# A change to a kernel

A Trainium2 kernel in raw Bass. Each change is traced through the code before it is run; then its result is given, and at the end why.

## The inputs

The reference program's inputs, by name, type and shape:

~~~text
x: float32 [32, 256, 128]
adj: float32 [256, 256]
L0_gnn_Wg0: float32 [128, 128]
L0_gnn_bg0: float32 [128]
L0_gnn_Wg1: float32 [128, 128]
L0_gnn_bg1: float32 [128]
L0_gnn_Wih: float32 [4, 512, 128]
L0_gnn_Whh: float32 [4, 512, 128]
L0_gnn_bih: float32 [4, 512]
L0_gnn_bhh: float32 [4, 512]
L1_gnn_W: float32 [128, 384]
~~~

## The kernel

This version passes the check below. Parts that the changes do not touch are left out, as marked.

~~~python
from contextlib import ExitStack
import concourse.bass as bass
from concourse import mybir
from concourse.alu_op_type import AluOpType as ALU
F32 = mybir.dt.float32
F32R = mybir.dt.float32r
BF16 = mybir.dt.bfloat16
ACT = mybir.ActivationFunctionType
AX = mybir.AxisListType
P = 128
MASKED = -1.0e30
EPS = 1e-05
def wait(eng, sem, value):
    if isinstance(value, int) and value <= 0:
        return
    eng.wait_ge(sem, value)
def graph_kernel(nc, x, adj, Wg0, bg0, Wg1, bg1, Wih, Whh, bih, bhh, Wqkv, out):
    B, T, D = x.shape
    SKIPS, G4, _ = Wih.shape
    GATES = G4 // P
    TOK = B * T
    UNIT = 512
    UNITS = TOK // UNIT
    BU = UNIT // T
    C = T // P
    CH = TOK // P
    HEADS = 4
    HD = D // HEADS
    SCALE = float(HD) ** -0.5
    assert D == P and T == 256 and GATES == 4 and SKIPS == 4
    x_v = x.rearrange("b (c p) d -> p (b c) d", p=P)
    out_v = out.rearrange("b (c p) d -> p (b c) d", p=P)
    with ExitStack() as top:
        def sb(name, shape, dt, ctx=top):
            return ctx.enter_context(nc.sbuf_tensor(name, shape, dt))
        def sem(name, ctx=top):
            return ctx.enter_context(nc.semaphore(name))
        res = sb("res", [P, CH, D], F32)
        h_hi = sb("h_hi", [P, TOK], F32R)
        h_lo = sb("h_lo", [P, TOK], F32R)
        ident = sb("ident", [P, P], F32)
# ... lines 42 to 45 left out
        head_rows = sb("head_rows", [P, HEADS], F32)
# ... lines 47 to 53 left out
        with ExitStack() as st:
# ... lines 55 to 68 left out
            bias = sb("bias", [P, SKIPS * GATES], F32, st)
# ... lines 70 to 86 left out
            bank = st.enter_context(nc.psum_tensor("bank", [P, 8, UNIT], F32))
# ... lines 88 to 131 left out
            UNITS_OF = {1: TOK // UNIT, 2: TOK // 2 // UNIT, 3: B // BATCHES4, 4: TOK // 4 // UNIT}
            WIN3 = T // 3
            N_OF = {1: UNIT, 2: UNIT, 3: BATCHES4 * WIN3, 4: UNIT}
            ITERS = {p: UNITS_OF[p] // 2 for p in UNITS_OF}
            GATES_OF = {p: 3 + 4 * (p - 1) for p in UNITS_OF}
            GATE_BASE = {p: sum(ITERS[q] * GATES_OF[q] for q in range(1, p)) for p in UNITS_OF}
            STEP_BASE = {p: sum(ITERS[q] * q for q in range(1, p)) for p in UNITS_OF}
            LATER_BASE = {p: sum(ITERS[q] * (q - 1) for q in range(1, p)) for p in UNITS_OF}
            ORDER0 = [2, 0, 3]
            ORDER = [2, 0, 1, 3]
# ... lines 142 to 153 left out
            def gates_before(p, seq, t):
                return GATE_BASE[p] + seq * GATES_OF[p] + (0 if t == 0 else 3 + 4 * (t - 1))
# ... lines 156 to 184 left out
            def _(sp):
                per = CH // len(x_loaded)
                sp.dma_start(adj_nat[:], adj.rearrange("(c p) s -> p c s", p=P)).then_inc(adj_loaded, 16)
                sp.dma_start(res[:, 0:per, :], x_v[:, 0:per, :]).then_inc(x_loaded[0], 16)
                sp.dma_start(w_nat[:, 0], Wih.rearrange("l (g r) k -> r l g k", r=P)).then_inc(wih_loaded, 16)
                sp.dma_start(w_nat[:, 1], Whh.rearrange("l (g r) k -> r l g k", r=P)).then_inc(whh_loaded, 16)
                for k in range(1, len(x_loaded)):
                    sp.dma_start(res[:, k * per:(k + 1) * per, :],
                                 x_v[:, k * per:(k + 1) * per, :]).then_inc(x_loaded[k], 16)
                sp.dma_start(wqkv[:], Wqkv).then_inc(wqkv_loaded, 16)
                sp.wait_ge(wqkv_loaded, 16)
            @block.gpsimd
            def _(pool):
                pool.memset(ident[:], 0.0).then_inc(ident_made, 1)
                pool.memset(head_rows[:], 1.0).then_inc(rows_made, 1)
                pool.wait_ge(ident_made, 1)
                pool.affine_select(out=ident[:], in_=ident[:], compare_op=ALU.not_equal, fill=1.0, base=0,
                                   pattern=[[-1, P]], channel_multiplier=1).then_inc(ident_made, 1)
                pool.wait_ge(rows_made, 1)
                pool.affine_select(out=head_rows[:], in_=head_rows[:], compare_op=ALU.is_ge, fill=0.0, base=0,
                                   pattern=[[-HD, HEADS]], channel_multiplier=1).then_inc(rows_made, 1)
                pool.wait_ge(rows_made, 2)
                pool.affine_select(out=head_rows[:], in_=head_rows[:], compare_op=ALU.is_ge, fill=0.0, base=HD - 1,
                                   pattern=[[HD, HEADS]], channel_multiplier=-1).then_inc(rows_made, 1)
                def split_x(n, slot):
                    if not there(n):
                        return
                    pool.wait_ge(s_xh, n + 1)
                    wait(pool, s_ax, n - 1)
                    pool.tensor_tensor(x_lo[:, slot], res[:, bass.ds(n * BU * C, BU * C), :],
                                       x_hi[:, slot].bitcast(F32), ALU.subtract).then_inc(s_xl, 1)
                def split_hw(n, slot):
                    if not there(n):
                        return
                    pool.wait_ge(s_hwh, n + 1)
                    wait(pool, s_h2p, n - 1)
                    pool.tensor_tensor(hw_lo[:, slot], hw[:, slot], hw_hi[:, slot].bitcast(F32),
                                       ALU.subtract).then_inc(s_hwl, 1)
                def graph_round(r, slot):
                    split_x(r + 2, slot)
                    split_hw(r, slot)
                split_x(0, 0)
                split_x(1, 1)
                graph_rounds(pool, graph_round)
                def step(p, seq, slot, t):
                    n = steps_before(p, seq, t)
                    unit = seq * 2 + slot
                    pool.wait_ge(hi_done[slot], n + 1)
                    full = cut(hid[:, slot], p)
                    if t == p - 1:
                        dst, hi = tokens(h_lo, p, unit, t), tokens(h_hi, p, unit, t)
                    else:
                        dst, hi = cut(hid_lo[:, slot], p), cut(hid_hi[:, slot], p)
                    pool.tensor_tensor(dst, full, hi.bitcast(F32), ALU.subtract).then_inc(lo_done[slot], 1)
                lstm_steps(pool, step)
# ... lines 240 to 513 left out
        with ExitStack() as st:
            hsum = sb("hsum", [P, 2, UNIT], F32, st)
            stats = sb("stats", [P, 2, BU * C, 6], F32, st)
            moments = sb("moments", [P, 2, BU * C, 2], F32, st)
            neg_mean = sb("neg_mean", [P, CH], F32, st)
            var = sb("var", [P, CH], F32, st)
            std = sb("std", [P, CH], F32, st)
            quot = sb("quot", [P, CH], F32, st)
            rstd = sb("rstd", [P, CH], F32, st)
            shift = sb("shift", [P, CH], F32, st)
            y_in = sb("y_in", [P, 2, C, D], F32, st)
            yT = sb("yT", [P, 2, T], F32, st)
            qk_hi = sb("qk_hi", [P, 2, 2 * T], F32R, st)
            qk_lo = sb("qk_lo", [P, 2, 2 * T], F32R, st)
            kp_hi = sb("kp_hi", [P, 2, HEADS, T], F32R, st)
            kp_lo = sb("kp_lo", [P, 2, HEADS, T], F32R, st)
# ... lines 530 to 537 left out
            attn = sb("attn", [P, 2, C, D], F32, st)
            bank = st.enter_context(nc.psum_tensor("bank2", [P, 8, UNIT], F32))
            SCORE_BANKS = [(0, 0), (1, 0), (0, 1), (1, 1)]
            PSUM_PT, PSUM_QKV, PSUM_O = 4, 6, 7
            s_hsum = sem("s_hsum", st)
            s_hT = sem("s_hT", st)
            s_y = sem("s_y", st)
            s_stats = sem("s_stats", st)
            s_moments = sem("s_moments", st)
            var_made = sem("var_made", st)
            std_made = sem("std_made", st)
            rstd_steps = sem("rstd_steps", st)
            normed = sem("normed", st)
            y_staged = [sem(f"y_staged{s}", st) for s in range(2)]
            s_yT = sem("s_yT", st)
            yT_made = sem("yT_made", st)
            s_qk = sem("s_qk", st)
            qk_hi_made = sem("qk_hi_made", st)
            qk_lo_made = sem("qk_lo_made", st)
            kp_made = sem("kp_made", st)
            s_v = sem("s_v", st)
            v_made = sem("v_made", st)
            s_scores = sem("s_scores", st)
# ... lines 561 to 570 left out
            attn_made = sem("attn_made", st)
            sum_made = sem("sum_made", st)
            stats2 = sem("stats2", st)
            moments2 = sem("moments2", st)
            out_written = sem("out_written", st)
            PAIR = HEADS // 2
            def batch_rounds(eng, batch_round):
                for r in range(-1, 3):
                    batch_round(r, r % 2)
                with eng.Fori(0, (B - 4) // 2) as it:
                    batch_round(it * 2 + 3, 1)
                    batch_round(it * 2 + 4, 0)
                for r in range(B - 1, B + 2):
                    batch_round(r, r % 2)
            def here(n):
                return not isinstance(n, int) or 0 <= n < B
            def wait_apart(eng, sem, value):
                eng.wait_ge(ident_made, 2)
                eng.wait_ge(sem, value)
            def norm_scales(dve, base):
                dve.wait_ge(std_made, base + 1)
                dve.reciprocal(quot[:], std[:]).then_inc(rstd_steps, 1)
                dve.wait_ge(rstd_steps, 6 * base + 1)
                dve.tensor_tensor(rstd[:], quot[:], var[:], ALU.mult).then_inc(rstd_steps, 1)
                dve.wait_ge(rstd_steps, 6 * base + 2)
                dve.tensor_tensor(quot[:], rstd[:], std[:], ALU.add).then_inc(rstd_steps, 1)
                dve.wait_ge(rstd_steps, 6 * base + 3)
                dve.reciprocal(std[:], quot[:]).then_inc(rstd_steps, 1)
                dve.wait_ge(rstd_steps, 6 * base + 4)
                dve.tensor_scalar(rstd[:], std[:], 2.0, None, ALU.mult).then_inc(rstd_steps, 1)
                dve.wait_ge(rstd_steps, 6 * base + 5)
                dve.scalar_tensor_tensor(shift[:], neg_mean[:], 1.0, rstd[:], ALU.mult,
                                         ALU.mult).then_inc(rstd_steps, 1)
            def norm_chunk(eng, chunk, done):
                ap = res[:, bass.ds(chunk, 1), :]
                eng.tensor_scalar(ap, ap, rstd[:, bass.ds(chunk, 1)], shift[:, bass.ds(chunk, 1)], ALU.mult,
                                  ALU.add).then_inc(done, 1)
            block = st.enter_context(nc.Block())
            @block.sync
            def _(sp):
                sp.wait_ge(normed, CH)
                def batch_round(r, slot):
                    if here(r + 1):
                        n = r + 1
                        wait(sp, s_yT, n - 1)
                        sp.dma_start(y_in[:, 1 - slot], res[:, bass.ds(n * C, C), :]).then_inc(y_staged[1 - slot], 16)
                batch_rounds(sp, batch_round)
                per = CH // 8
                for k in range(8):
                    sp.wait_ge(normed, CH + (k + 1) * per)
                    sp.dma_start(out_v[:, k * per:(k + 1) * per, :],
                                 res[:, k * per:(k + 1) * per, :]).then_inc(out_written, 16)
                sp.wait_ge(out_written, 16 * 8)
            @block.gpsimd
            def _(pool):
                for n in range(2):
                    pool.tensor_tensor(hsum[:, n], h_hi[:, n * UNIT:(n + 1) * UNIT].bitcast(F32),
                                       h_lo[:, n * UNIT:(n + 1) * UNIT].bitcast(F32), ALU.add).then_inc(s_hsum, 1)
                with pool.Fori(1, UNITS // 2) as it:
                    for slot in range(2):
                        n = it * 2 + slot
                        pool.wait_ge(s_hT, n - 1)
                        pool.tensor_tensor(hsum[:, slot], h_hi[:, bass.ds(n * UNIT, UNIT)].bitcast(F32),
                                           h_lo[:, bass.ds(n * UNIT, UNIT)].bitcast(F32), ALU.add).then_inc(s_hsum, 1)
                def batch_round(r, slot):
                    if here(r + 1):
                        n, nxt = r + 1, 1 - slot
                        for pair in range(2):
                            heads = slice(pair * PAIR, (pair + 1) * PAIR)
                            rows = head_rows[:, heads].unsqueeze(2).broadcast_to([P, PAIR, T])
                            for part, made, dst in ((qk_hi, qk_hi_made, kp_hi), (qk_lo, qk_lo_made, kp_lo)):
                                pool.wait_ge(made, n + 1)
                                if pair == 0:
                                    wait(pool, s_scores, (n - 1) * 4)
                                k_b = part[:, nxt, T:2 * T].bitcast(F32).unsqueeze(1).broadcast_to([P, PAIR, T])
                                pool.tensor_tensor(dst[:, nxt, heads, :], k_b, rows, ALU.mult).then_inc(kp_made, 1)
                batch_rounds(pool, batch_round)
            @block.scalar
            def _(act):
                act.wait_ge(var_made, 2 * UNITS)
                act.activation(std[:], var[:], ACT.Sqrt).then_inc(std_made, 1)
                def scores_exp(r, slot, k):
                    if here(r):
                        c, pair = SCORE_BANKS[k]
                        if k == 0:
                            wait(act, s_probT, (r - 1) * 4)
                            wait(act, inv_made, r - 1)
                        act.wait_ge(bias_ready, r * 4 + k + 1)
                        for j in range(PAIR):
                            h = pair * PAIR + j
                            col = c * HEADS + h
                            ins = act.activation(prob[:, slot, c, h, :], bank[:, k, j * T:(j + 1) * T], ACT.Exp,
                                                 bias=exp_bias[:, slot, col:col + 1], scale=SCALE,
                                                 accum_out=prob_sum[:, slot, col:col + 1])
                        ins.then_inc(exp_done, 1)
                def batch_round(r, slot):
                    nxt = 1 - slot
                    if here(r + 1):
                        act.wait_ge(s_yT, r + 2)
                        wait(act, s_v, r)
                        act.activation(yT[:, nxt], bank[:, PSUM_QKV, 0:T], ACT.Copy).then_inc(yT_made, 1)
                    scores_exp(r - 1, nxt, 3)
                    scores_exp(r, slot, 0)
                    if here(r + 1):
                        act.wait_ge(s_qk, r + 2)
                        wait(act, s_scores, r * 4)
                        wait(act, kp_made, r * 4)
                        act.activation(qk_hi[:, nxt], bank[:, PSUM_QKV, :], ACT.Copy).then_inc(qk_hi_made, 1)
                    if here(r - 1):
                        for h in range(2, HEADS):
                            act.wait_ge(s_probT, (r - 1) * 4 + h + 1)
                            wait(act, s_o, r - 1)
                            act.activation(probT[:, h].rearrange("p c t -> p (c t)"), bank[:, PSUM_PT + h % 2, :],
                                           ACT.Copy).then_inc(probT_act, 1)
                    scores_exp(r, slot, 1)
                    scores_exp(r, slot, 2)
                    if here(r):
                        act.wait_ge(s_v, r + 1)
                        wait(act, s_o, r - 1)
                        act.activation(v[:, slot].rearrange("p c d -> p (c d)"), bank[:, PSUM_QKV, 0:C * D],
                                       ACT.Copy).then_inc(v_made, 1)
                    if here(r - 1):
                        act.wait_ge(s_o, r)
                        wait(act, s_oT, r - 1)
                        act.activation(oT[:], bank[:, PSUM_O, 0:T], ACT.Copy).then_inc(oT_made, 1)
                batch_rounds(act, batch_round)
                act.wait_ge(var_made, 2 * UNITS + 2 * B)
                act.activation(std[:], var[:], ACT.Sqrt).then_inc(std_made, 1)
            @block.vector
            def _(dve):
                def keep_moments(chunk, slot, count, done):
                    dve.tensor_scalar(var[:, bass.ds(chunk, count)], moments[:, slot, 0:count, 1], EPS, None,
                                      ALU.add).then_inc(done, 1)
                    dve.tensor_scalar(neg_mean[:, bass.ds(chunk, count)], moments[:, slot, 0:count, 0], -1.0, None,
                                      ALU.mult).then_inc(done, 1)
                def residual(n, slot):
                    chunks = BU * C
                    ap = res[:, bass.ds(n * chunks, chunks), :]
                    dve.wait_ge(s_hT, n + 1)
                    dve.scalar_tensor_tensor(ap, bank[:, PSUM_PT + slot, :].rearrange("p (c d) -> p c d", d=D), 0.5,
                                             ap, ALU.mult, ALU.add).then_inc(s_y, 1)
                    wait_apart(dve, s_y, n + 1)
                    for k in range(chunks):
                        ins = dve.bn_stats(stats[:, slot, k, :], res[:, bass.ds(n * chunks + k, 1), :])
                    ins.then_inc(s_stats, 1)
                    wait_apart(dve, s_stats, n + 1)
                    for k in range(chunks):
                        ins = dve.bn_aggr(moments[:, slot, k, :], stats[:, slot, k, :])
                    ins.then_inc(s_moments, 1)
                    dve.wait_ge(s_moments, n + 1)
                    keep_moments(n * chunks, slot, chunks, var_made)
                residual(0, 0)
                residual(1, 1)
                with dve.Fori(1, UNITS // 2) as it:
                    residual(it * 2, 0)
                    residual(it * 2 + 1, 1)
                dve.wait_ge(var_made, 2 * UNITS)
                norm_scales(dve, 0)
                dve.wait_ge(rstd_steps, 6)
                with dve.Fori(0, CH // 4) as it:
                    for k in range(4):
                        norm_chunk(dve, it * 4 + k, normed)
                def row_max(r, slot, k):
                    if here(r):
                        c, pair = SCORE_BANKS[k]
                        cols = slice(c * HEADS + pair * PAIR, c * HEADS + (pair + 1) * PAIR)
                        dve.wait_ge(s_scores, r * 4 + k + 1)
                        wait(dve, exp_done, (r - 1) * 4)
                        dve.tensor_reduce(neg_max[:, slot, cols], bank[:, k, :].rearrange("p (h t) -> p h t", t=T),
                                          AX.X, ALU.max, negate=True).then_inc(max_made, 1)
                        dve.wait_ge(max_made, r * 4 + k + 1)
                        dve.tensor_scalar(exp_bias[:, slot, cols], neg_max[:, slot, cols], SCALE, None,
                                          ALU.mult).then_inc(bias_ready, 1)
                def batch_round(r, slot):
                    nxt = 1 - slot
                    if here(r - 2):
                        dve.wait_ge(exp_done, (r - 1) * 4)
                        dve.reciprocal(inv_sum[:, slot], prob_sum[:, slot]).then_inc(inv_made, 1)
                    if here(r - 1):
                        for h in range(2):
                            dve.wait_ge(s_probT, (r - 1) * 4 + h + 1)
                            wait(dve, s_o, r - 1)
                            dve.tensor_copy(probT[:, h].rearrange("p c t -> p (c t)"),
                                            bank[:, PSUM_PT + h % 2, :]).then_inc(probT_dve, 1)
                    row_max(r, slot, 0)
                    if here(r + 1):
                        dve.wait_ge(qk_hi_made, r + 2)
                        wait(dve, s_scores, r * 4)
                        wait(dve, kp_made, r * 4)
                        dve.tensor_tensor(qk_lo[:, nxt], bank[:, PSUM_QKV, :], qk_hi[:, nxt].bitcast(F32),
                                          ALU.subtract).then_inc(qk_lo_made, 1)
                    if here(r - 2):
                        n = r - 2
                        dve.wait_ge(s_oT, r - 1)
                        dve.wait_ge(inv_made, r - 1)
                        dve.tensor_tensor(attn[:, slot].rearrange("p c (h d) -> p (c h) d", d=HD),
                                          bank[:, PSUM_O, T:2 * T].rearrange("p (g d) -> p g d", d=HD),
                                          inv_sum[:, slot].unsqueeze(2).broadcast_to([P, C * HEADS, HD]),
                                          ALU.mult).then_inc(attn_made, 1)
                        dve.wait_ge(attn_made, r - 1)
                        ap = res[:, bass.ds(n * C, C), :]
                        dve.tensor_tensor(ap, ap, attn[:, slot], ALU.add).then_inc(sum_made, 1)
                    row_max(r, slot, 1)
                    if here(r - 2):
                        n = r - 2
                        wait_apart(dve, sum_made, r - 1)
                        for c in range(C):
                            ins = dve.bn_stats(stats[:, slot, c, :], res[:, bass.ds(n * C + c, 1), :])
                        ins.then_inc(stats2, 1)
                    row_max(r, slot, 2)
                    if here(r - 2):
                        wait_apart(dve, stats2, r - 1)
                        for c in range(C):
                            ins = dve.bn_aggr(moments[:, slot, c, :], stats[:, slot, c, :])
                        ins.then_inc(moments2, 1)
                    row_max(r, slot, 3)
                    if here(r - 2):
                        dve.wait_ge(moments2, r - 1)
                        keep_moments((r - 2) * C, slot, C, var_made)
                batch_rounds(dve, batch_round)
                dve.wait_ge(var_made, 2 * UNITS + 2 * B)
                norm_scales(dve, 1)
                dve.wait_ge(rstd_steps, 12)
                with dve.Fori(0, CH // 4) as it:
                    for k in range(4):
                        norm_chunk(dve, it * 4 + k, normed)
            @block.tensor
            def _(pe):
                def back_transpose(n, slot):
                    pe.wait_ge(s_hsum, n + 1)
                    wait(pe, s_y, n - 1)
                    for k in range(BU * C):
                        last = pe.transpose(bank[:, PSUM_PT + slot, k * P:(k + 1) * P],
                                            hsum[:, slot, k * P:(k + 1) * P], ident[:])
                    last.then_inc(s_hT, 1)
                back_transpose(0, 0)
                back_transpose(1, 1)
                with pe.Fori(1, UNITS // 2) as it:
                    back_transpose(it * 2, 0)
                    back_transpose(it * 2 + 1, 1)
                def scores(r, slot, k):
                    if here(r):
                        c, pair = SCORE_BANKS[k]
                        heads = slice(pair * PAIR, (pair + 1) * PAIR)
                        wait(pe, exp_done, (r - 1) * 4 + k + 1)
                        pe.matmul(bank[:, k, :], ident_bf[:], mask[:, c, :].unsqueeze(1).broadcast_to([P, PAIR, T]),
                                  start=True, stop=False)
                        pe.wait_ge(qk_lo_made, r + 1)
                        pe.wait_ge(kp_made, r * 4 + 2 * pair + 2)
                        q_hi = qk_hi[:, slot, c * P:(c + 1) * P]
                        q_lo = qk_lo[:, slot, c * P:(c + 1) * P]
                        k_hi, k_lo = (a[:, slot, heads, :].rearrange("p h t -> p (h t)") for a in (kp_hi, kp_lo))
                        pe.matmul(bank[:, k, :], q_hi, k_hi, start=False, stop=False)
                        pe.matmul(bank[:, k, :], q_hi, k_lo, start=False, stop=False)
                        pe.matmul(bank[:, k, :], q_lo, k_hi, start=False, stop=True).then_inc(s_scores, 1)
                def prob_transposes(n, slot, h):
                    if here(n):
                        if h < 2:
                            pe.wait_ge(exp_done, n * 4 + 2)
                            wait(pe, probT_act, n * 2 - 1 + h)
                        else:
                            pe.wait_ge(exp_done, n * 4 + 4)
                            pe.wait_ge(probT_dve, n * 2 + h - 1)
                        for kc in range(C):
                            for c in range(C):
                                last = pe.transpose(bank[:, PSUM_PT + h % 2, kc * T + c * P:kc * T + (c + 1) * P],
                                                    prob[:, slot, c, h, kc * P:(kc + 1) * P], ident[:])
                        last.then_inc(s_probT, 1)
                def batch_round(r, slot):
                    nxt = 1 - slot
                    if here(r + 1):
                        pe.wait_ge(y_staged[nxt], 8 * (r + 1) + (8 if nxt else 16))
                        wait(pe, qk_lo_made, r + 1)
                        wait(pe, v_made, r)
                        for c in range(C):
                            last = pe.transpose(bank[:, PSUM_QKV, c * P:(c + 1) * P], y_in[:, nxt, c, :], ident[:])
                        last.then_inc(s_yT, 1)
                    prob_transposes(r - 1, nxt, 0)
                    prob_transposes(r - 1, nxt, 1)
                    scores(r, slot, 0)
                    if here(r - 2):
                        pe.wait_ge(oT_made, r - 1)
                        for c in range(C):
                            last = pe.transpose(bank[:, PSUM_O, T + c * P:T + (c + 1) * P], oT[:, c * P:(c + 1) * P],
                                                ident[:])
                        last.then_inc(s_oT, 1)
                    if here(r + 1):
                        pe.wait_ge(yT_made, r + 2)
                        for j in range(2):
                            last = pe.matmul(bank[:, PSUM_QKV, j * T:(j + 1) * T], wqkv[:, j * D:(j + 1) * D], yT[:, nxt],
                                             start=True, stop=True)
                        last.then_inc(s_qk, 1)
                    prob_transposes(r - 1, nxt, 2)
                    prob_transposes(r - 1, nxt, 3)
                    scores(r, slot, 1)
                    scores(r, slot, 2)
                    if here(r):
                        if here(r + 1):
                            pe.wait_ge(qk_lo_made, r + 2)
                        for c in range(C):
                            last = pe.matmul(bank[:, PSUM_QKV, c * D:(c + 1) * D], yT[:, slot, c * P:(c + 1) * P],
                                             wqkv[:, 2 * D:3 * D], start=True, stop=True)
                        last.then_inc(s_v, 1)
                    if here(r - 1):
                        pe.wait_ge(probT_dve, r * 2)
                        pe.wait_ge(probT_act, r * 2)
                        pe.wait_ge(v_made, r)
                        wait(pe, attn_made, r - 1)
                        for kc in range(C):
                            for h in range(HEADS):
                                rows = slice(h * HD, (h + 1) * HD)
                                last = pe.matmul(bank[rows, PSUM_O, 0:T], v[:, nxt, kc, rows], probT[:, h, kc, :],
                                                 start=(kc == 0), stop=(kc == C - 1))
                        last.then_inc(s_o, 1)
                    scores(r, slot, 3)
                batch_rounds(pe, batch_round)
_INS = ['x', 'adj', 'L0_gnn_Wg0', 'L0_gnn_bg0', 'L0_gnn_Wg1', 'L0_gnn_bg1', 'L0_gnn_Wih', 'L0_gnn_Whh',
        'L0_gnn_bih', 'L0_gnn_bhh', 'L1_gnn_W']
_OUTS = [((32, 256, 128), 'float32')]
def kernel(**inputs):
# ... lines 891 to 896 left out
    for name in _INS:
        a = _np.ascontiguousarray(inputs[name])
        arrays[f"in_{name}_dram"] = a
        args.append(nc.dram_tensor(f"in_{name}_dram", a.shape, _mybir.dt.from_np(a.dtype), kind="ExternalInput").ap())
    for i, (shape, dtype) in enumerate(_OUTS):
        dt = _mybir.dt.from_np(_np.dtype(dtype))
        args.append(nc.dram_tensor(f"out_{i}_dram", shape, dt, kind="ExternalOutput").ap())
# ... lines 904 to 908 left out
~~~

## The check

Each version is built for the chip and then run in the instruction-level simulator with its race detector on. The run must end, and the outputs must be finite and agree with the reference within bounds. A version can fail by a data race, a semaphore race, a deadlock, NaN or inf, wrong values, a read of memory that it has not written, or a refusal by the build. The simulator fills memory that was never written with NaN and refuses most reads of bytes that still belong to an earlier tile.

## Change 1, to the kernel above

~~~diff
--- before.py
+++ after.py
@@ -512,15 +512,16 @@
                                      False, True).then_inc(pre_done[slot], 1)
                 lstm_steps(pe, step)
         with ExitStack() as st:
-            hsum = sb("hsum", [P, 2, UNIT], F32, st)
-            stats = sb("stats", [P, 2, BU * C, 6], F32, st)
-            moments = sb("moments", [P, 2, BU * C, 2], F32, st)
-            neg_mean = sb("neg_mean", [P, CH], F32, st)
-            var = sb("var", [P, CH], F32, st)
-            std = sb("std", [P, CH], F32, st)
-            quot = sb("quot", [P, CH], F32, st)
-            rstd = sb("rstd", [P, CH], F32, st)
-            shift = sb("shift", [P, CH], F32, st)
+            hsum = sb("hsum", [P, 2, T], F32, st)
+            stats = sb("stats", [P, 2, 2 * C, 6], F32, st)
+            moments = sb("moments", [P, 2, 2 * C, 2], F32, st)
+            eps_col = sb("eps_col", [P, 1], F32, st)
+            log_var = sb("log_var", [P, 2 * C], F32, st)
+            root = sb("root", [P, 2 * C], F32, st)
+            root_sq = sb("root_sq", [P, 2 * C], F32, st)
+            root_err = sb("root_err", [P, 2 * C], F32, st)
+            root_fix = sb("root_fix", [P, 2 * C], F32, st)
+            rstd = sb("rstd", [P, 2, 2 * C], F32, st)
             y_in = sb("y_in", [P, 2, C, D], F32, st)
             yT = sb("yT", [P, 2, T], F32, st)
             qk_hi = sb("qk_hi", [P, 2, 2 * T], F32R, st)
@@ -542,12 +543,21 @@
             s_hsum = sem("s_hsum", st)
             s_hT = sem("s_hT", st)
             s_y = sem("s_y", st)
-            s_stats = sem("s_stats", st)
-            s_moments = sem("s_moments", st)
-            var_made = sem("var_made", st)
-            std_made = sem("std_made", st)
-            rstd_steps = sem("rstd_steps", st)
-            normed = sem("normed", st)
+            y_stats = sem("y_stats", st)
+            y_normed = sem("y_normed", st)
+            sum_made = sem("sum_made", st)
+            sum_stats = sem("sum_stats", st)
+            out_centred = sem("out_centred", st)
+            out_normed = sem("out_normed", st)
+            out_written = sem("out_written", st)
+            eps_set = sem("eps_set", st)
+            moments_made = sem("moments_made", st)
+            log_made = sem("log_made", st)
+            root_made = sem("root_made", st)
+            root_sq_made = sem("root_sq_made", st)
+            root_err_made = sem("root_err_made", st)
+            root_fix_made = sem("root_fix_made", st)
+            rstd_made = sem("rstd_made", st)
             y_staged = [sem(f"y_staged{s}", st) for s in range(2)]
             s_yT = sem("s_yT", st)
             yT_made = sem("yT_made", st)
@@ -569,86 +579,86 @@
             s_oT = sem("s_oT", st)
             inv_made = sem("inv_made", st)
             attn_made = sem("attn_made", st)
-            sum_made = sem("sum_made", st)
-            stats2 = sem("stats2", st)
-            moments2 = sem("moments2", st)
-            out_written = sem("out_written", st)
             PAIR = HEADS // 2
+            LEAD = 4
+            LAG = 3
             def batch_rounds(eng, batch_round):
-                for r in range(-1, 3):
+                for r in range(-LEAD, LAG + 2):
                     batch_round(r, r % 2)
-                with eng.Fori(0, (B - 4) // 2) as it:
-                    batch_round(it * 2 + 3, 1)
-                    batch_round(it * 2 + 4, 0)
-                for r in range(B - 1, B + 2):
+                with eng.Fori(0, (B - LEAD - LAG - 3) // 2) as it:
+                    batch_round(it * 2 + LAG + 2, 1)
+                    batch_round(it * 2 + LAG + 3, 0)
+                for r in range(B - LEAD - 1, B + LAG):
                     batch_round(r, r % 2)
             def here(n):
                 return not isinstance(n, int) or 0 <= n < B
-            def wait_apart(eng, sem, value):
+            def wait_apart(eng, *pairs):
                 eng.wait_ge(ident_made, 2)
-                eng.wait_ge(sem, value)
-            def norm_scales(dve, base):
-                dve.wait_ge(std_made, base + 1)
-                dve.reciprocal(quot[:], std[:]).then_inc(rstd_steps, 1)
-                dve.wait_ge(rstd_steps, 6 * base + 1)
-                dve.tensor_tensor(rstd[:], quot[:], var[:], ALU.mult).then_inc(rstd_steps, 1)
-                dve.wait_ge(rstd_steps, 6 * base + 2)
-                dve.tensor_tensor(quot[:], rstd[:], std[:], ALU.add).then_inc(rstd_steps, 1)
-                dve.wait_ge(rstd_steps, 6 * base + 3)
-                dve.reciprocal(std[:], quot[:]).then_inc(rstd_steps, 1)
-                dve.wait_ge(rstd_steps, 6 * base + 4)
-                dve.tensor_scalar(rstd[:], std[:], 2.0, None, ALU.mult).then_inc(rstd_steps, 1)
-                dve.wait_ge(rstd_steps, 6 * base + 5)
-                dve.scalar_tensor_tensor(shift[:], neg_mean[:], 1.0, rstd[:], ALU.mult,
-                                         ALU.mult).then_inc(rstd_steps, 1)
-            def norm_chunk(eng, chunk, done):
-                ap = res[:, bass.ds(chunk, 1), :]
-                eng.tensor_scalar(ap, ap, rstd[:, bass.ds(chunk, 1)], shift[:, bass.ds(chunk, 1)], ALU.mult,
-                                  ALU.add).then_inc(done, 1)
+                for semaphore, value in pairs:
+                    wait(eng, semaphore, value)
+            def tokens_of(n):
+                return res[:, bass.ds(n * C, C), :]
+            def scales_in(r):
+                return not isinstance(r, int) or r > -LEAD
+            def scale_columns(r):
+                return slice(0 if here(r + LEAD - 1) else C, 2 * C if here(r - LAG) else C)
+            def scale_round(r):
+                return r + LEAD
             block = st.enter_context(nc.Block())
             @block.sync
             def _(sp):
-                sp.wait_ge(normed, CH)
                 def batch_round(r, slot):
-                    if here(r + 1):
-                        n = r + 1
-                        wait(sp, s_yT, n - 1)
-                        sp.dma_start(y_in[:, 1 - slot], res[:, bass.ds(n * C, C), :]).then_inc(y_staged[1 - slot], 16)
+                    if here(r + LEAD - 1):
+                        n = r + LEAD - 1
+                        if isinstance(r, int):
+                            wait(sp, s_yT, n - 1)
+                        sp.wait_ge(y_normed, n + 1)
+                        sp.dma_start(y_in[:, 1 - slot], tokens_of(n)).then_inc(y_staged[1 - slot], 16)
+                    if here(r - LAG):
+                        n = r - LAG
+                        sp.wait_ge(out_normed, n + 1)
+                        sp.dma_start(out_v[:, bass.ds(n * C, C), :], tokens_of(n)).then_inc(out_written, 16)
                 batch_rounds(sp, batch_round)
-                per = CH // 8
-                for k in range(8):
-                    sp.wait_ge(normed, CH + (k + 1) * per)
-                    sp.dma_start(out_v[:, k * per:(k + 1) * per, :],
-                                 res[:, k * per:(k + 1) * per, :]).then_inc(out_written, 16)
-                sp.wait_ge(out_written, 16 * 8)
+                sp.wait_ge(out_written, 16 * B)
             @block.gpsimd
             def _(pool):
-                for n in range(2):
-                    pool.tensor_tensor(hsum[:, n], h_hi[:, n * UNIT:(n + 1) * UNIT].bitcast(F32),
-                                       h_lo[:, n * UNIT:(n + 1) * UNIT].bitcast(F32), ALU.add).then_inc(s_hsum, 1)
-                with pool.Fori(1, UNITS // 2) as it:
-                    for slot in range(2):
-                        n = it * 2 + slot
-                        pool.wait_ge(s_hT, n - 1)
-                        pool.tensor_tensor(hsum[:, slot], h_hi[:, bass.ds(n * UNIT, UNIT)].bitcast(F32),
-                                           h_lo[:, bass.ds(n * UNIT, UNIT)].bitcast(F32), ALU.add).then_inc(s_hsum, 1)
+                pool.memset(eps_col[:], EPS).then_inc(eps_set, 1)
+                def head_keys(n, slot, pair):
+                    heads = slice(pair * PAIR, (pair + 1) * PAIR)
+                    rows = head_rows[:, heads].unsqueeze(2).broadcast_to([P, PAIR, T])
+                    for part, made, dst in ((qk_hi, qk_hi_made, kp_hi), (qk_lo, qk_lo_made, kp_lo)):
+                        pool.wait_ge(made, n + 1)
+                        if pair == 0:
+                            wait(pool, s_scores, (n - 1) * 4)
+                        k_b = part[:, slot, T:2 * T].bitcast(F32).unsqueeze(1).broadcast_to([P, PAIR, T])
+                        pool.tensor_tensor(dst[:, slot, heads, :], k_b, rows, ALU.mult).then_inc(kp_made, 1)
                 def batch_round(r, slot):
+                    nxt = 1 - slot
+                    if here(r + LEAD):
+                        n = r + LEAD
+                        wait_apart(pool, (s_hT, n - 1))
+                        pool.tensor_tensor(hsum[:, slot], h_hi[:, bass.ds(n * T, T)].bitcast(F32),
+                                           h_lo[:, bass.ds(n * T, T)].bitcast(F32), ALU.add).then_inc(s_hsum, 1)
                     if here(r + 1):
-                        n, nxt = r + 1, 1 - slot
-                        for pair in range(2):
-                            heads = slice(pair * PAIR, (pair + 1) * PAIR)
-                            rows = head_rows[:, heads].unsqueeze(2).broadcast_to([P, PAIR, T])
-                            for part, made, dst in ((qk_hi, qk_hi_made, kp_hi), (qk_lo, qk_lo_made, kp_lo)):
-                                pool.wait_ge(made, n + 1)
-                                if pair == 0:
-                                    wait(pool, s_scores, (n - 1) * 4)
-                                k_b = part[:, nxt, T:2 * T].bitcast(F32).unsqueeze(1).broadcast_to([P, PAIR, T])
-                                pool.tensor_tensor(dst[:, nxt, heads, :], k_b, rows, ALU.mult).then_inc(kp_made, 1)
+                        head_keys(r + 1, nxt, 0)
+                    if here(r - 2):
+                        n = r - 2
+                        wait_apart(pool, (attn_made, n + 1))
+                        pool.tensor_tensor(tokens_of(n), tokens_of(n), attn[:, slot], ALU.add).then_inc(sum_made, 1)
+                    if here(r + 1):
+                        head_keys(r + 1, nxt, 1)
+                    if here(r - LAG):
+                        n = r - LAG
+                        mean = moments[:, nxt, C:2 * C, 0].unsqueeze(2).broadcast_to([P, C, D])
+                        scale = rstd[:, slot, C:2 * C].unsqueeze(2).broadcast_to([P, C, D])
+                        wait_apart(pool, (moments_made, scale_round(r)))
+                        pool.tensor_tensor(tokens_of(n), tokens_of(n), mean, ALU.subtract).then_inc(out_centred, 1)
+                        wait_apart(pool, (out_centred, n + 1), (rstd_made, scale_round(r)))
+                        pool.tensor_tensor(tokens_of(n), tokens_of(n), scale, ALU.mult).then_inc(out_normed, 1)
                 batch_rounds(pool, batch_round)
             @block.scalar
             def _(act):
-                act.wait_ge(var_made, 2 * UNITS)
-                act.activation(std[:], var[:], ACT.Sqrt).then_inc(std_made, 1)
+                act.wait_ge(eps_set, 1)
                 def scores_exp(r, slot, k):
                     if here(r):
                         c, pair = SCORE_BANKS[k]
@@ -670,66 +680,41 @@
                         wait(act, s_v, r)
                         act.activation(yT[:, nxt], bank[:, PSUM_QKV, 0:T], ACT.Copy).then_inc(yT_made, 1)
                     scores_exp(r - 1, nxt, 3)
-                    scores_exp(r, slot, 0)
                     if here(r + 1):
                         act.wait_ge(s_qk, r + 2)
                         wait(act, s_scores, r * 4)
                         wait(act, kp_made, r * 4)
                         act.activation(qk_hi[:, nxt], bank[:, PSUM_QKV, :], ACT.Copy).then_inc(qk_hi_made, 1)
+                    scores_exp(r, slot, 0)
                     if here(r - 1):
                         for h in range(2, HEADS):
                             act.wait_ge(s_probT, (r - 1) * 4 + h + 1)
                             wait(act, s_o, r - 1)
                             act.activation(probT[:, h].rearrange("p c t -> p (c t)"), bank[:, PSUM_PT + h % 2, :],
                                            ACT.Copy).then_inc(probT_act, 1)
-                    scores_exp(r, slot, 1)
-                    scores_exp(r, slot, 2)
                     if here(r):
                         act.wait_ge(s_v, r + 1)
                         wait(act, s_o, r - 1)
                         act.activation(v[:, slot].rearrange("p c d -> p (c d)"), bank[:, PSUM_QKV, 0:C * D],
                                        ACT.Copy).then_inc(v_made, 1)
+                    if scales_in(r):
+                        k, cols = scale_round(r), scale_columns(r)
+                        act.wait_ge(moments_made, k)
+                        wait(act, root_made, k - 1)
+                        act.activation(log_var[:, cols], moments[:, nxt, cols, 1], ACT.Ln,
+                                       bias=eps_col[:]).then_inc(log_made, 1)
+                        act.wait_ge(log_made, k)
+                        wait(act, rstd_made, k - 1)
+                        act.activation(root[:, cols], log_var[:, cols], ACT.Exp, scale=-0.5).then_inc(root_made, 1)
+                    scores_exp(r, slot, 1)
+                    scores_exp(r, slot, 2)
                     if here(r - 1):
                         act.wait_ge(s_o, r)
                         wait(act, s_oT, r - 1)
                         act.activation(oT[:], bank[:, PSUM_O, 0:T], ACT.Copy).then_inc(oT_made, 1)
                 batch_rounds(act, batch_round)
-                act.wait_ge(var_made, 2 * UNITS + 2 * B)
-                act.activation(std[:], var[:], ACT.Sqrt).then_inc(std_made, 1)
             @block.vector
             def _(dve):
-                def keep_moments(chunk, slot, count, done):
-                    dve.tensor_scalar(var[:, bass.ds(chunk, count)], moments[:, slot, 0:count, 1], EPS, None,
-                                      ALU.add).then_inc(done, 1)
-                    dve.tensor_scalar(neg_mean[:, bass.ds(chunk, count)], moments[:, slot, 0:count, 0], -1.0, None,
-                                      ALU.mult).then_inc(done, 1)
-                def residual(n, slot):
-                    chunks = BU * C
-                    ap = res[:, bass.ds(n * chunks, chunks), :]
-                    dve.wait_ge(s_hT, n + 1)
-                    dve.scalar_tensor_tensor(ap, bank[:, PSUM_PT + slot, :].rearrange("p (c d) -> p c d", d=D), 0.5,
-                                             ap, ALU.mult, ALU.add).then_inc(s_y, 1)
-                    wait_apart(dve, s_y, n + 1)
-                    for k in range(chunks):
-                        ins = dve.bn_stats(stats[:, slot, k, :], res[:, bass.ds(n * chunks + k, 1), :])
-                    ins.then_inc(s_stats, 1)
-                    wait_apart(dve, s_stats, n + 1)
-                    for k in range(chunks):
-                        ins = dve.bn_aggr(moments[:, slot, k, :], stats[:, slot, k, :])
-                    ins.then_inc(s_moments, 1)
-                    dve.wait_ge(s_moments, n + 1)
-                    keep_moments(n * chunks, slot, chunks, var_made)
-                residual(0, 0)
-                residual(1, 1)
-                with dve.Fori(1, UNITS // 2) as it:
-                    residual(it * 2, 0)
-                    residual(it * 2 + 1, 1)
-                dve.wait_ge(var_made, 2 * UNITS)
-                norm_scales(dve, 0)
-                dve.wait_ge(rstd_steps, 6)
-                with dve.Fori(0, CH // 4) as it:
-                    for k in range(4):
-                        norm_chunk(dve, it * 4 + k, normed)
                 def row_max(r, slot, k):
                     if here(r):
                         c, pair = SCORE_BANKS[k]
@@ -760,54 +745,75 @@
                         dve.tensor_tensor(qk_lo[:, nxt], bank[:, PSUM_QKV, :], qk_hi[:, nxt].bitcast(F32),
                                           ALU.subtract).then_inc(qk_lo_made, 1)
                     if here(r - 2):
-                        n = r - 2
                         dve.wait_ge(s_oT, r - 1)
                         dve.wait_ge(inv_made, r - 1)
+                        wait(dve, sum_made, r - 3)
                         dve.tensor_tensor(attn[:, slot].rearrange("p c (h d) -> p (c h) d", d=HD),
                                           bank[:, PSUM_O, T:2 * T].rearrange("p (g d) -> p g d", d=HD),
                                           inv_sum[:, slot].unsqueeze(2).broadcast_to([P, C * HEADS, HD]),
                                           ALU.mult).then_inc(attn_made, 1)
-                        dve.wait_ge(attn_made, r - 1)
-                        ap = res[:, bass.ds(n * C, C), :]
-                        dve.tensor_tensor(ap, ap, attn[:, slot], ALU.add).then_inc(sum_made, 1)
                     row_max(r, slot, 1)
+                    if scales_in(r):
+                        k, cols = scale_round(r), scale_columns(r)
+                        dve.wait_ge(root_made, k)
+                        dve.tensor_tensor(root_sq[:, cols], root[:, cols], root[:, cols],
+                                          ALU.mult).then_inc(root_sq_made, 1)
+                    row_max(r, slot, 2)
+                    if scales_in(r):
+                        dve.wait_ge(root_sq_made, k)
+                        dve.scalar_tensor_tensor(root_err[:, cols], moments[:, nxt, cols, 1], EPS, root_sq[:, cols],
+                                                 ALU.add, ALU.mult).then_inc(root_err_made, 1)
+                    if here(r + LEAD):
+                        n = r + LEAD
+                        dve.wait_ge(s_hT, n + 1)
+                        if here(r):
+                            dve.wait_ge(v_made, r + 1)
+                        dve.scalar_tensor_tensor(tokens_of(n), bank[:, PSUM_QKV, T:2 * T].rearrange(
+                            "p (c d) -> p c d", d=D), 0.5, tokens_of(n), ALU.mult, ALU.add).then_inc(s_y, 1)
+                    if scales_in(r):
+                        dve.wait_ge(root_err_made, k)
+                        dve.tensor_scalar(root_fix[:, cols], root_err[:, cols], -0.5, 1.5, ALU.mult,
+                                          ALU.add).then_inc(root_fix_made, 1)
+                    row_max(r, slot, 3)
+                    if scales_in(r):
+                        dve.wait_ge(root_fix_made, k)
+                        wait(dve, out_normed, r - LAG - 1)
+                        dve.tensor_tensor(rstd[:, slot, cols], root_fix[:, cols], root[:, cols],
+                                          ALU.mult).then_inc(rstd_made, 1)
+                    if here(r + LEAD):
+                        n = r + LEAD
+                        wait_apart(dve, (s_y, n + 1))
+                        for c in range(C):
+                            ins = dve.bn_stats(stats[:, slot, c, :], res[:, bass.ds(n * C + c, 1), :])
+                        ins.then_inc(y_stats, 1)
+                    if here(r + LEAD - 1):
+                        n = r + LEAD - 1
+                        wait_apart(dve, (rstd_made, scale_round(r)))
+                        for c in range(C):
+                            ap = res[:, bass.ds(n * C + c, 1), :]
+                            ins = dve.tensor_scalar(ap, ap, moments[:, nxt, c, 0:1], rstd[:, slot, c:c + 1],
+                                                    ALU.subtract, ALU.mult)
+                        ins.then_inc(y_normed, 1)
                     if here(r - 2):
                         n = r - 2
-                        wait_apart(dve, sum_made, r - 1)
+                        wait_apart(dve, (sum_made, n + 1))
                         for c in range(C):
-                            ins = dve.bn_stats(stats[:, slot, c, :], res[:, bass.ds(n * C + c, 1), :])
-                        ins.then_inc(stats2, 1)
-                    row_max(r, slot, 2)
-                    if here(r - 2):
-                        wait_apart(dve, stats2, r - 1)
-                        for c in range(C):
+                            ins = dve.bn_stats(stats[:, slot, C + c, :], res[:, bass.ds(n * C + c, 1), :])
+                        ins.then_inc(sum_stats, 1)
+                    if here(r + LEAD) or here(r - 2):
+                        waits = []
+                        if here(r + LEAD):
+                            waits.append((y_stats, r + LEAD + 1))
+                        if here(r - 2):
+                            waits.append((sum_stats, r - 1))
+                        wait_apart(dve, *waits, (out_centred, r - LAG))
+                        cols = range(0 if here(r + LEAD) else C, 2 * C if here(r - 2) else C)
+                        for c in cols:
                             ins = dve.bn_aggr(moments[:, slot, c, :], stats[:, slot, c, :])
-                        ins.then_inc(moments2, 1)
-                    row_max(r, slot, 3)
-                    if here(r - 2):
-                        dve.wait_ge(moments2, r - 1)
-                        keep_moments((r - 2) * C, slot, C, var_made)
+                        ins.then_inc(moments_made, 1)
                 batch_rounds(dve, batch_round)
-                dve.wait_ge(var_made, 2 * UNITS + 2 * B)
-                norm_scales(dve, 1)
-                dve.wait_ge(rstd_steps, 12)
-                with dve.Fori(0, CH // 4) as it:
-                    for k in range(4):
-                        norm_chunk(dve, it * 4 + k, normed)
             @block.tensor
             def _(pe):
-                def back_transpose(n, slot):
-                    pe.wait_ge(s_hsum, n + 1)
-                    wait(pe, s_y, n - 1)
-                    for k in range(BU * C):
-                        last = pe.transpose(bank[:, PSUM_PT + slot, k * P:(k + 1) * P],
-                                            hsum[:, slot, k * P:(k + 1) * P], ident[:])
-                    last.then_inc(s_hT, 1)
-                back_transpose(0, 0)
-                back_transpose(1, 1)
-                with pe.Fori(1, UNITS // 2) as it:
-                    back_transpose(it * 2, 0)
-                    back_transpose(it * 2 + 1, 1)
                 def scores(r, slot, k):
                     if here(r):
                         c, pair = SCORE_BANKS[k]
@@ -842,6 +848,7 @@
                         pe.wait_ge(y_staged[nxt], 8 * (r + 1) + (8 if nxt else 16))
                         wait(pe, qk_lo_made, r + 1)
                         wait(pe, v_made, r)
+                        wait(pe, s_y, r + LEAD)
                         for c in range(C):
                             last = pe.transpose(bank[:, PSUM_QKV, c * P:(c + 1) * P], y_in[:, nxt, c, :], ident[:])
                         last.then_inc(s_yT, 1)
@@ -863,14 +870,23 @@
                     prob_transposes(r - 1, nxt, 2)
                     prob_transposes(r - 1, nxt, 3)
                     scores(r, slot, 1)
-                    scores(r, slot, 2)
+                    if here(r + 1):
+                        pe.wait_ge(qk_lo_made, r + 2)
+                    if here(r + LEAD):
+                        n = r + LEAD
+                        pe.wait_ge(s_hsum, n + 1)
+                        if isinstance(r, int) and r <= 0:
+                            wait(pe, s_y, n)
+                        for c in range(C):
+                            last = pe.transpose(bank[:, PSUM_QKV, T + c * P:T + (c + 1) * P],
+                                                hsum[:, slot, c * P:(c + 1) * P], ident[:])
+                        last.then_inc(s_hT, 1)
                     if here(r):
-                        if here(r + 1):
-                            pe.wait_ge(qk_lo_made, r + 2)
                         for c in range(C):
                             last = pe.matmul(bank[:, PSUM_QKV, c * D:(c + 1) * D], yT[:, slot, c * P:(c + 1) * P],
                                              wqkv[:, 2 * D:3 * D], start=True, stop=True)
                         last.then_inc(s_v, 1)
+                    scores(r, slot, 2)
                     if here(r - 1):
                         pe.wait_ge(probT_dve, r * 2)
                         pe.wait_ge(probT_act, r * 2)
~~~

### Trace

1. The diff in order.
- Hunk 1: `hsum` shrinks to `[P, 2, T]`. `stats` and `moments` become `2 * C` columns per slot. `eps_col`, `log_var`, `root`, `root_sq`, `root_err`, `root_fix` and `rstd[P, 2, 2C]` replace `var`, `std`, `quot`, `shift`.
- Hunk 2: new semaphores `y_stats`, `y_normed`, `moments_made`, `log_made`, `root_*`, `rstd_made`, `out_centred`, `out_normed`; `s_y`, `s_hT`, `s_hsum` stay.
- Hunk 3: `LEAD = 4`, `LAG = 3`, new `batch_rounds`, and new SP and Pool rounds.
- Hunk 4 (scalar): `scores_exp(r, slot, 0)` moves behind `qk_hi`; the Ln/Exp pair goes between `v` and the exps of k = 1, 2.
- Hunk 5 (vector): the residual, both normalisation statistics and one Newton step enter the round; the prologue goes.
- Hunks 6 and 7 (tensor): `wait(pe, s_y, r + LEAD)` before the y transpose; the back transpose writes bank 6 columns T:2T; `scores(r, slot, 2)` moves behind `s_v`.

2. Rounds. With B = 32, static rounds run -4..4, then `Fori(0, 11)` gives r = 5..26 by `it * 2 + 5` (slot 1) and `it * 2 + 6` (slot 0). Static rounds 27..34 follow. Inside the loop `here` is always true: r + 4 reaches 30 and r - 3 starts at 2, both in range. No batch is skipped or doubled.

3. SP: does y_in get overwritten too early in the loop, where the `s_yT` wait is dropped? Round r stages n = r + 3 into slot `1 - slot`, last used by batch r + 1. `y_normed` >= r + 4 comes from DVE round r, behind `dve.wait_ge(qk_hi_made, r + 2)`. That follows `s_qk` r + 2, then `yT_made` r + 2, then `s_yT` r + 2. The transpose of batch r + 1 is therefore complete. `y_staged` counts agree: batch 5 is the third in slot 1, 48 = 8*5 + 8. The next DMA on one semaphore starts only after PE consumed the previous full count, so early increments cannot mix.

4. Moments. DVE increments `moments_made` in rounds -4..33, so after round r - 1 the count is r + 4 = `scale_round(r)`. At r = -3 that is 1; at r = 34 it is 38. The columns aggregated in round r - 1 start at 0 if `here(r + 3)` and end at 2C if `here(r - 3)`, exactly `scale_columns(r)`. No unwritten column is read at r = -3 (columns 0:2) or r = 34 (columns 2:4).

5. Reuse of moments and rstd. Is `moments[:, slot]` overwritten in round r while Pool reads it for n = r - 4? `(out_centred, r - LAG)` counts exactly that read. ACT's Ln read lies before `root_made`, which DVE has waited for. For `rstd[:, slot]`, Pool's last reader is batch r - 5, and `wait(dve, out_normed, r - LAG - 1)` is r - 4, its count. `root` is rewritten only after `rstd_made` k - 1, its last DVE reader. `log_var` is guarded by `root_made` k - 1.

6. New operands. Pool touches `hsum`, `res`, `attn`, `moments`, `rstd`, all SBUF. The only PSUM readers added are on DVE, with one PSUM input each. `eps_col` is written before `eps_set` 1, which ACT waits for. The dependent DVE steps `root_sq`, `root_err`, `root_fix`, `rstd` each have a completion wait in between, which the Trainium skill's VectorE page lists among the cures for a stale same-engine read-after-write.

7. Attention sum, now on Pool: `attn_made` n + 1 precedes it. DVE rewrites `attn[:, slot]` in round r after `sum_made` r - 3, which counts batch r - 4, the former owner of the slot. The statistics wait for `sum_made` n + 1.

8. Bank 6. PE order in round r: y transpose, qk matmul, back transpose at T:2T, v matmul. ACT reads yT, then qk_hi; DVE reads qk_lo after `qk_hi_made`; PE waits `qk_lo_made` r + 2 before the back transpose. DVE's residual read waits `s_hT` n + 1 and, for r >= 0, `v_made` r + 1, so neither the v matmul nor ACT's v read overlaps it. The next y transpose waits for `s_y`. For r = -4..-2 no y transpose exists, and `wait(pe, s_y, n)` orders successive back transposes. No collision appears in these rounds.

9. Mid-trip cycle check, r = 10. PE: `scores(10, 1)`, then `qk_lo_made` 12, `s_hsum` 15, back transpose, v matmul. Pool's hsum for 14 needs `s_hT` 13, set in PE round 8. ACT: v (`s_v` 11), then `moments_made` 14 from DVE round 9, giving `root_made` 14. DVE: `row_max` 1 needs PE's scores 1, ahead of v; then `root_made` 14. `row_max` 2 needs scores 2, whose requirements are `exp_done` 39 and `kp_made` 44, both available. `attn_made` 9 on DVE precedes PE's O matmul. The round completes.

10. Tail of the new PE wait. Under `if here(r + 1):` stands `wait(pe, s_y, r + LEAD)`. The guard admits r up to 30. The only increment of `s_y` is DVE's `scalar_tensor_tensor(...).then_inc(s_y, 1)` under `if here(r + LEAD)`, which runs for r = -4..27, 32 times.
- r = 27: PE waits for 31, produced in round 26.
- r = 28: waits for 32, produced in DVE round 27.
- r = 29: `here(30)` is true, and the wait is for 33.
Can anything supply a 33rd? DVE round 28 has `here(32)` false. The old `residual` calls are removed, and `s_y` is incremented nowhere else in this scope. Does `wait` clamp? It returns only for an integer <= 0; 33 goes to `eng.wait_ge`.

11. Consequence. PE stops in round 29 before the y transpose of batch 30. `s_yT` stays at 30; ACT round 29 waits for 31 at its first line. DVE waits for `s_probT` of batch 28, which PE would issue only after the stuck wait. Pool waits for `qk_hi_made` 31. SP cannot reach its final 512 of `out_written`. Nothing can release PE.

12. Other tail waits: `out_centred` in round 33 wants 30, available from Pool round 32; `y_staged` for batch 31 is 8*31 + 8 = 256, the sixteenth DMA. Those counts exist. Only the `s_y` target exceeds its total.

13. Weighing: the ordering before round 29 traces clean, and the missing 33rd increment is certain on every schedule. The expected first failure is a hang near the end of the batch rounds, with PE waiting on `s_y`.

Verdict before the run: it deadlocks (chance of passing: 3 in 100).

### Result

The version deadlocked.

~~~text
DeadlockException: Deadlock detected!
simulate(): machine quiescent with 9 timeline(s) still parked — deadlock:
  The program has branches, so an instruction said to be still to come may never run.
  Core 0: PE is stuck at I-5667 (Matmult, kernel.py:853): s_y (Sem163) is 32 and must be >= 33. Everything found on this core that adds to it has run; DVE I-4565 (TensorScalarPtr, kernel.py:771) is the last in program order.
  Core 0: DVE is stuck at I-4657 (EventSemaphore, just before kernel.py:738): s_probT (Sem193) is 112 and must be >= 113. PE I-5674 (Matmult, kernel.py:842) would add 1, but comes 6 instructions after I-5667, where PE is stuck; 15 more instructions would add to it.
  Core 0: SP is stuck at I-2997 (DMACopy, kernel.py:620): out_normed (Sem169) is 26 and must be >= 27. PL I-3295 (TensorTensor, kernel.py:657) would add 1, but comes 11 instructions after I-3277, where PL is stuck; 5 more instructions would add to it.
  Core 0: PL is stuck at I-3277 (EventSemaphore, just before kernel.py:634): qk_hi_made (Sem184) is 30 and must be >= 31. ACT I-3759 (Activation, kernel.py:687) would add 1, but comes 5 instructions after I-3751, where ACT is stuck; 1 more instruction would add to it.
  Core 0: ACT is stuck at I-3751 (EventSemaphore, just before kernel.py:681): s_yT (Sem181) is 30 and must be >= 31. PE I-5668 (Matmult, kernel.py:853) would add 1, but comes 1 instruction after I-5667, where PE is stuck; 1 more instruction would add to it.
~~~

## Trying a fix

Step 10 found this fault: PE at I-5667 wants `s_y` >= 33, but its count ends at 32. The line at fault is `wait(pe, s_y, r + LEAD)`. A repair must ask only for residuals that exist, so the guard belongs there, not on an extra increment.

~~~diff
--- before.py
+++ after.py
@@ -849,5 +849,6 @@
                         wait(pe, qk_lo_made, r + 1)
                         wait(pe, v_made, r)
-                        wait(pe, s_y, r + LEAD)
+                        if here(r + LEAD - 1):
+                            wait(pe, s_y, r + LEAD)
                         for c in range(C):
                             last = pe.transpose(bank[:, PSUM_QKV, c * P:(c + 1) * P], y_in[:, nxt, c, :], ident[:])
~~~

The wait now runs through round 28, where it asks for the last count, 32. Rounds 29 and 30 follow it in PE order and have no later residual to protect in bank 6. The loop and early rounds are unchanged. Other printed tail targets fit: `moments_made` 38, `rstd_made` 38, `out_centred` 30 and `out_normed` 32. The remaining risk is an ordering fault or an error in the values that the hang hid; a pass is likely. Chance of passing: 91 in 100.

The patched version passed the check.

The pass confirms that the missing count was the fault that stopped the run and that the tail completes. It does not show each tail count to be tight, and the patched version was not run on a chip. The patch cures the fault: it drops only the two waits that asked for residuals 33 and 34, which do not exist. No overlap and no part of the change is given up. In the static rounds, where `r` is an integer, clamping the target to `B` should serve as well; that was not run.

## Why change 1 failed

A wait target above the total of all increments is never met. The helper `wait` does not prevent this: it skips only integers of 0 or less and passes 33 on to `wait_ge`. Before the change, `back_transpose` and `residual` ran over the same units, so no `s_y` target could pass the total, and `sp.wait_ge(normed, CH)` kept the y transposes behind all residuals.

A chip would hang too, since the count falls short on any schedule; the Trainium skill's page on debugging hangs lists unsatisfiable semaphore waits as a cause. Not run on a chip.

The trace in hindsight. The forecast was right. Step 10 decided it, by setting the guard of the wait against the guard of the increment, and step 11 followed the stall through the other engines as the message reports it. The pass of the patched version supports the ordering found in steps 3 to 9 and the tail counts of step 12 in the simulator, though it proves nothing for a chip. The deciding steps used printed lines only.

To carry over. When a software-pipelined round gains a wait whose producer runs at a different lead, compare the last target the wait's guard admits with the total number of increments the producer's guard allows.
